# A change to a kernel

A Trainium2 kernel in raw Bass. Each change is traced through the code before it is run; then its result is given, and at the end why.

## The inputs

From the reference program:

~~~python
kernel_name = 'mk_seq_postln_d1_jaxref_r4_f3a9bd'
_drawn_inputs = setup_inputs
def setup_inputs(seed: int=0):
    np.random.seed(seed)
    _w = jnp.asarray
    def _L0_attn_setup():
        import jax, jax.numpy as jnp
        import numpy as np
        B, L, D = (2, 512, 256)
        H = 16
        DH = D // H
        def rope_tables(seq_len, dim):
            inv_freq = 1.0 / 10000.0 ** (jnp.arange(0, dim, 2, dtype=jnp.float32) / dim)
            t = jnp.arange(seq_len, dtype=jnp.float32)
            freqs = jnp.outer(t, inv_freq)
            emb = jnp.concatenate([freqs, freqs], -1)
            return (jnp.cos(emb), jnp.sin(emb))
        def rotate_half(x):
            x1, x2 = (x[..., :x.shape[-1] // 2], x[..., x.shape[-1] // 2:])
            return jnp.concatenate([-x2, x1], axis=-1)
        key = jax.random.key(seed)
        k1, k2, k3 = jax.random.split(key, 3)
        x = jax.random.normal(k1, (B, L, D), dtype=jnp.float32)
        Wqkv = jax.random.normal(k2, (D, 3 * D), dtype=jnp.float32) / np.sqrt(D)
        Wo = jax.random.normal(k3, (D, D), dtype=jnp.float32) / np.sqrt(D)
        return {'x': x, 'Wqkv': Wqkv, 'Wo': Wo}
    _L0_attn_in = _L0_attn_setup()
    def _L0_ffn_setup():
        import jax, jax.numpy as jnp
        import numpy as np
        D, H, O, E, TOPK = (256, 1024, 256, 8, 2)
        B, S = (4, 256)
        key = jax.random.key(seed)
        ks = jax.random.split(key, 12)
        std = 0.02
        return {'hidden_states': jax.random.normal(ks[0], (B, S, D), dtype=jnp.float32), 'norm_weight': jnp.ones((D,), dtype=jnp.float32), 'router_w': jax.random.normal(ks[1], (E, D), dtype=jnp.float32) * std, 'sw1': jax.random.normal(ks[2], (D, H), dtype=jnp.float32) * (1.0 / np.sqrt(D)), 'sb1': jnp.zeros((H,), dtype=jnp.float32), 'sw2': jax.random.normal(ks[3], (H, O), dtype=jnp.float32) * (1.0 / np.sqrt(H)), 'sb2': jnp.zeros((O,), dtype=jnp.float32), 'ew1': jax.random.normal(ks[4], (E, D, H), dtype=jnp.float32) * (1.0 / np.sqrt(D)), 'eb1': jnp.zeros((E, H), dtype=jnp.float32), 'ew2': jax.random.normal(ks[5], (E, H, O), dtype=jnp.float32) * (1.0 / np.sqrt(H)), 'eb2': jnp.zeros((E, O), dtype=jnp.float32)}
    _L0_ffn_in = _L0_ffn_setup()
    _d = {'L0_attn_x': _L0_attn_in['x'], 'L0_attn_Wqkv': _L0_attn_in['Wqkv'], 'L0_attn_Wo': _L0_attn_in['Wo'], 'L0_ffn_norm_weight': _L0_ffn_in['norm_weight'], 'L0_ffn_router_w': _L0_ffn_in['router_w'], 'L0_ffn_sw1': _L0_ffn_in['sw1'], 'L0_ffn_sb1': _L0_ffn_in['sb1'], 'L0_ffn_sw2': _L0_ffn_in['sw2'], 'L0_ffn_sb2': _L0_ffn_in['sb2'], 'L0_ffn_ew1': _L0_ffn_in['ew1'], 'L0_ffn_eb1': _L0_ffn_in['eb1'], 'L0_ffn_ew2': _L0_ffn_in['ew2'], 'L0_ffn_eb2': _L0_ffn_in['eb2']}
    _x0 = _d['L0_attn_x']
    _d['L0_attn_x'] = jax.random.normal(jax.random.fold_in(jax.random.key(seed), 1), (8, 512, 256), dtype=_x0.dtype)
    del _x0
    return _d
def setup_inputs(seed=0):
    import zlib
    import numpy as np
    out = dict(_drawn_inputs(seed))
    spreads = {'L0_ffn_norm_weight': (1.0, 0.2),
     'L0_ffn_sb1': (0.0, 0.1),
     'L0_ffn_sb2': (0.0, 0.1),
     'L0_ffn_eb1': (0.0, 0.1),
     'L0_ffn_eb2': (0.0, 0.1)}
    factors = {}
    for name, (base, spread) in spreads.items():
        noise = np.random.default_rng([zlib.crc32(name.encode()), seed]).standard_normal(out[name].shape)
        drawn = base * np.exp(spread * noise) if base else spread * noise
        out[name] = jnp.asarray(drawn.astype(out[name].dtype))
    for name, factor in factors.items():
        out[name] = (out[name] * factor).astype(out[name].dtype)
    return out
~~~

## The kernel

This version passes the check below. Parts that the changes do not touch are left out, as marked.

~~~python
from contextlib import ExitStack
import concourse.bass as bass
from concourse import mybir
import numpy as np
F32 = mybir.dt.float32
F32R = mybir.dt.float32r
BF16 = mybir.dt.bfloat16
U32 = mybir.dt.uint32
I32 = mybir.dt.int32
ALU = mybir.AluOpType
ACT = mybir.ActivationFunctionType
AX_X = mybir.AxisListType.X
P = 128
HOME = 4
SPARE_ROWS = 6
SPARE = SPARE_ROWS * P
class Program:
    def __init__(self, nc, ctx):
        self.nc, self.ctx = nc, ctx
        self.block = ctx.enter_context(nc.Block())
        self.ended = []
    def after_last(self, eng):
        for s, v in self.ended:
            eng.wait_ge(s, v)
class Steps:
    def __init__(self, pr, ctx, tag):
        self.pr, self.ctx, self.tag = pr, ctx, tag
    def sb(self, name, shape, dt):
        return self.ctx.enter_context(self.pr.nc.sbuf_tensor(f"{self.tag}_{name}", shape, dt))
    def ps(self, name, shape, dt):
# ... lines 31 to 37 stand in the diff
    B = T // L
    NT = L // P
    DC = D // P
# ... lines 41 to 52 left out
    QK_LEAD, V_LEAD = 6, 4
# ... lines 54 to 60 left out
    RING = 4
# ... lines 62 to 65 left out
    with ExitStack() as ctx:
# ... lines 67 to 78 left out
        zeros = zero[:, SPARE_ROWS * row:]
# ... lines 80 to 105 left out
        s_x = [a.sem(f"x_loaded{i}") for i in range(2)]
# ... lines 107 to 110 left out
        s_zero = a.sem("slots_zeroed")
# ... lines 112 to 141 left out
        def wait(eng, it, s, v, per_group):
            if it is None and v <= 0:
                return
            assert v > 0, (v, s)
            eng.wait_ge(s, at(it, v, per_group))
        def groups(eng, period, after_loop=None, passes=PASSES):
# ... lines 148 to 166 left out
        def _(sp):
            x_seq = xT.rearrange("(c p) (b l) -> b p c l", p=P, l=L)
            out_seq = attn_out.rearrange("(b t p) d -> b p t d", t=NT, p=P)
            sp.dma_start(w[:, :, :], Wqkv.rearrange("(c p) n -> p c n", p=P)).then_inc(s_w, 16)
            sp.dma_start(xt[:, 0, :, :], x_seq[0]).then_inc(s_x[0], 16)
            sp.dma_start(cos[:, :, :], rope_cos).then_inc(s_tab, 16)
            sp.dma_start(sin[:, :, :], rope_sin).then_inc(s_tab, 16)
            sp.dma_start(xt[:, 1, :, :], x_seq[1]).then_inc(s_x[1], 16)
            sp.wait_ge(s_init, 5)
            sp.dma_start(blank[:, :, D:].bitcast(U32), spares).then_inc(s_blank, 16)
            slots = slots_x.rearrange("(c r p) d -> c p r d", r=SPARE_ROWS, p=P)
            CHUNKS = slots.shape[0]
# ... lines 179 to 184 stand in the diff
                return seq[bass.ds(b + it * 2, 1)].rearrange("o p a b -> p (o a) b")
            def load_x(b, it):
                wait(sp, it, s_xl, b - 1, 1 / HG)
                sp.dma_start(xt[:, b % 2, :, :], one(x_seq, b, it)).then_inc(s_x[b % 2], 16)
# ... lines 189 to 196 left out
            def period(p, it):
                if (p + QK_LEAD) % NT == 0 and valid((p + QK_LEAD) // NT + 2, B):
                    load_x((p + QK_LEAD) // NT + 2, it)
                if p >= NT and p % NT == 0:
                    store_out(p // NT - 1, it)
# ... lines 202 to 208 stand in the diff
                    for b in range(B - 1):
                        if b >= B - 3:
                            sp.wait_ge(s_ost[b % 2], 16 * (b // 2 + 1))
                        norm.load_attention(sp, attn_out, b)
            sp.wait_ge(s_init, 8)
            groups(sp, period, passes=PASSES - 1)
            for k in range(2):
                sp.wait_ge(s_ost[k], 16 * (B // 2))
            norm.load_attention(sp, attn_out, B - 1)
        @block.gpsimd
        def _(pool):
# ... lines 220 to 239 left out
            def period(p, it):
# ... lines 241 to 245 left out
                if tile >= FILL:
                    wait(pool, it, s_qrd, tile + 1, 1)
                    pool.tensor_tensor(rr[:, :], rc[:, :], rs[:, :], ALU.add).then_inc(s_rr, 1)
# ... lines 249 to 260 left out
        def _(pe):
# ... lines 262 to 290 left out
            QK, OUT, MAX, VALUE = range(4)
            def take_psX(p, use, it):
                if it is not None:
                    last = {QK: (s_vev, p + V_LEAD, 1), OUT: (s_qrd, p + QK_LEAD + 1, 1),
                            MAX: (s_onrm, p, 1), VALUE: (s_mev, p + 2, 1)}[use]
                    wait(pe, it, *last)
# ... lines 297 to 322 left out
            def project(tile, c, it, value):
# ... lines 324 to 329 left out
                rows = slice(t * P, (t + 1) * P)
# ... lines 331 to 335 left out
            def period(p, it):
# ... lines 337 to 358 left out
        def _(act):
            def exps(n, it):
# ... lines 361 to 363 left out
                act.activation(prob[:, n % PR, :], psB[B_BANK[n % U]][:, :], ACT.Exp, scale=SCALE).then_inc(s_exp, 1)
            def copy_head(h, it):
                g = h // G
                wait(act, it, s_tmm, h + 1, G)
                act.activation(qk[0:KR, g % RING, :, h % G, :], psT[0:KR, :, :], ACT.Copy).then_inc(s_tev, 1)
            def copy_out(g, it):
                wait(act, it, s_pv, NT * (g + 1), NT)
                act.activation(oT[:, :], psV[:, :], ACT.Copy).then_inc(s_oev, 1)
            def copy_v(tile, it):
# ... lines 373 to 376 left out
                act.activation(V[:, b % 2, t, :, 0:DH], psX[:, 0:D].rearrange("p (h d) -> p h d", d=DH), ACT.Copy).then_inc(s_vev, 1)
            def spread(tile, it):
# ... lines 379 to 384 left out
                act.activation(k[:, :, 1, :], k[:, :, 4, :], ACT.Copy).then_inc(s_stk, 1)
            def x_hi(b, it):
                v = 16 * (b // 2 + 1)
                act.wait_ge(s_x[b % 2], v if it is None else v + it * 16)
                wait(act, it, s_vmm, NT * (b - 1), 1)
                act.activation(xh[:, b % 2], xt[:, b % 2], ACT.Copy).then_inc(s_xh, 1)
            act.wait_ge(s_w, 16)
            act.activation(wh[:, :, :], w[:, :, :], ACT.Copy).then_inc(s_wh, 1)
# ... lines 393 to 396 left out
            act.activation(qk[96:96 + PIECES, :, 1, :, :], zeros[96:96 + PIECES, 0:L].unsqueeze(1).unsqueeze(1).to_broadcast([PIECES, RING, G, L]),
                           ACT.Copy, bias=1.0).then_inc(s_const, 1)
            def period(p, it):
# ... lines 400 to 416 left out
        def _(dve):
            LINKS = 4
            done = [0]
            def link(ins):
                ins.then_inc(s_dve, 1)
                done[0] += 1
# ... lines 423 to 447 left out
            def norm_out(g, k, it):
# ... lines 449 to 453 left out
                else:
# ... lines 455 to 461 left out
                    dve.tensor_tensor(ob[:, b % 2, :, hg * G * DH:(hg + 1) * G * DH].rearrange("p t (j d) -> p t j d", d=DH),
                                      o[:, :, 0:DH].rearrange("p (t j) d -> p t j d", j=G),
                                      rden[:, :].rearrange("p (t j) -> p t j", j=G).unsqueeze(3).to_broadcast([P, NT, G, DH]),
                                      ALU.mult).then_inc(s_onrm, 1)
            def rope(tile, k, it):
# ... lines 467 to 476 left out
                else:
                    dve.tensor_tensor(heads_of(rs)[:, :, half:], x[:, :, 0:half], table(sin, half, DH), ALU.mult).then_inc(s_qrd, 1)
            def add_turned(tile):
                dve.wait_ge(s_qrd, tile + 1)
                dve.tensor_tensor(rr[:, :], rc[:, :], rs[:, :], ALU.add).then_inc(s_rr, 1)
# ... lines 482 to 507 left out
            def period(p, it):
# ... lines 509 to 532 left out
        pr.ended = [(s_onrm, NG)]
EARLY_BLOCKS = 11
class NormInputs:
    def __init__(self, pr, ctx, T, L, D, E):
        a = Steps(pr, ctx, "pre")
        self.NT, DC = L // P, D // P
        self.acc = a.sb("acc", [P, T // P, D], F32)
# ... lines 540 to 542 left out
        self.s_at = [a.sem(f"attention_loaded{b}") for b in range(T // L)]
# ... lines 544 to 551 left out
    def load_constants(self, sp, x, Wo, norm_w, router_wT):
        x_blk = x.rearrange("(b t p) d -> b p t d", t=self.NT, p=P)
        sp.dma_start(self.wo, Wo.rearrange("(c p) n -> p c n", p=P)).then_inc(self.s_wo, 16)
        sp.dma_start(self.first_x, x_blk[0]).then_inc(self.s_xr[0], 16)
        sp.dma_start(self.rw, router_wT.rearrange("(c p) e -> p c e", p=P)).then_inc(self.s_w, 16)
        sp.dma_start(self.nw, norm_w.partition_broadcast(P)).then_inc(self.s_w, 16)
    def load_attention(self, sp, attn, b):
        src = attn.rearrange("(b t p) d -> b p t d", t=self.NT, p=P)
        sp.dma_start(self.acc[:, b * self.NT:(b + 1) * self.NT, :], src[b]).then_inc(self.s_at[b], 16)
def norm_and_route(pr, x, attn, sw1, sb1c, sw2, sb2, tri, marks, homes, lists, given, m):
    T, D = attn.shape
    DC, NT = D // P, given.NT
    E = m.logits.shape[2]
    rows = lists.rows
    NB = T // (NT * P)
    TILES = NB * NT
    SWP = DC * sw1.shape[1] // 512
    SPLIT_FROM = 6
    QT, RING = 4, 8
    assert TILES % QT == 0
    with ExitStack() as ctx:
# ... lines 573 to 593 left out
        s_y = a.sem("residual_added")
# ... lines 595 to 609 left out
        def _(sp):
            x_blk = x.rearrange("(b t p) d -> b p t d", t=NT, p=P)
            pr.after_last(sp)
            for b in range(NB):
                if b >= 2:
                    sp.wait_ge(s_y, NT * (b - 1))
# ... lines 616 to 627 left out
        def _(pool):
            pr.after_last(pool)
            pool.wait_ge(s_w, 32)
            for i in range(TILES):
                pool.wait_ge(s_x1, i + 1)
                pool.tensor_tensor(rows[:, i, 0:D], m.acc[:, i, :], nw, ALU.mult).then_inc(s_xw, 1)
# ... lines 634 to 649 left out
        def _(pe):
            pr.after_last(pe)
            for slot in range(SLOTS):
                turn, proj, norm, route = stages(slot, (0, 1, 9, 10))
                if turn is not None:
                    i = turn
                    b, t = i // NT, i % NT
                    if t == 0:
                        pe.wait_ge(given.s_at[b], 16)
# ... lines 659 to 663 left out
                if proj is not None:
# ... lines 665 to 668 left out
                    if i >= 2:
                        pe.wait_ge(s_y, i - 1)
# ... lines 671 to 682 left out
                if route is not None:
# ... lines 684 to 687 left out
                    if i % QT == 0 and i >= 2 * QT:
                        pe.wait_ge(s_lcp, i // QT - 1)
# ... lines 690 to 694 left out
        def _(act):
            pr.after_last(act)
            for slot in range(SLOTS):
                turn, scale, norm, route = stages(slot, (0, 8, 9, 10))
                dev, rms = four(slot, 5), four(slot, 6)
                if turn is not None:
# ... lines 701 to 704 left out
                    act.activation(aT[:, i % 2, :], psT[i % 2][:, 0:D], ACT.Copy).then_inc(s_tcp, 1)
                if SPLIT_FROM <= slot < SPLIT_FROM + 4 * SWP and (slot - SPLIT_FROM) % 2 == 0:
                    q = (slot - SPLIT_FROM) // 2
                    act.wait_ge(s_sw, 32)
                    act.activation(m.sw_hi[q // SWP][:, q % SWP, :], sw[q // SWP][:, q % SWP, :], ACT.Copy).then_inc(s_swh, 1)
                if dev is not None:
                    act.wait_ge(s_var, QT * (dev + 1))
# ... lines 712 to 715 left out
                if scale is not None:
                    i = scale
                    act.wait_ge(s_irms, i // QT + 1)
                    act.wait_ge(s_xw, i + 1)
                    act.activation(rows[:, i, 0:D], rows[:, i, 0:D], ACT.Identity, scale=sd[:, i % RING, 3:4]).then_inc(s_row, 1)
                if norm is not None:
                    i = norm
                    act.wait_ge(s_ntr, i + 1)
                    act.activation(m.rowsT[:, :, i * P:(i + 1) * P], psN[i % 2][:, 0:D].rearrange("p (c q) -> p c q", c=DC),
                                   ACT.Copy).then_inc(s_ncp, 1)
                if route is not None and route % QT == QT - 1:
                    q = route // QT
                    act.wait_ge(s_log, route + 1)
                    act.activation(m.logits[:, q * QT:q * QT + QT, :], psL[q % 2][:, 0:QT * E].rearrange("p (t e) -> p t e", e=E),
                                   ACT.Copy).then_inc(s_lcp, 1)
        @block.vector
        def _(dve):
            done = [0]
            def link(ins):
                ins.then_inc(s_dve, 1)
                done[0] += 1
                dve.wait_ge(s_dve, done[0])
            pr.after_last(dve)
            for slot in range(SLOTS):
                proj, scale = stages(slot, (1, 6))
                dev, rms = four(slot, 5), four(slot, 6)
                if scale is not None:
                    i = scale
                    dve.tensor_scalar(m.acc[:, i, :], y[:, i % RING, :], mv[:, i % RING, 0:1], sd[:, i % RING, 1:2],
                                      ALU.subtract, ALU.mult).then_inc(s_x1, 1)
                if proj is not None:
# ... lines 747 to 751 left out
                    dve.tensor_tensor(y[:, i % RING, :], psP[i % 2][:, 0:D], xr[b % 2][:, t, :], ALU.add).then_inc(s_y, 1)
                    dve.wait_ge(s_y, i + 1)
                    link(dve.bn_stats(st[:, i % RING, :], y[:, i % RING, :]))
                    dve.bn_aggr(mv[:, i % RING, :], st[:, i % RING, :]).then_inc(s_var, 1)
                if dev is not None:
                    r = ring(dev)
                    dve.wait_ge(s_sd, dev + 1)
                    link(dve.reciprocal(sd[:, r, 1], sd[:, r, 0]))
                    link(dve.tensor_tensor(ms[:, r, 0], mv[:, r, 1], sd[:, r, 1], ALU.mult))
                    dve.tensor_tensor(ms[:, r, 1], ms[:, r, 0], sd[:, r, 1], ALU.mult).then_inc(s_ms, 1)
# ... lines 762 to 765 left out
        pr.ended = [(s_lcp, TILES // QT), (s_swl, 2 * SWP), (s_sb, 32)]
class DispatchInputs:
    def __init__(self, pr, ctx, marks, T, D):
# ... lines 769 to 781 stand in the diff
        self.k, self.it, self.base = k, it, base
        self.parity = k % 2
        self.n = k if it is None else k + it * 2
# ... lines 785 to 790 left out
    def wait(self, eng, s, per, off):
        v = per * self.k + off
        if self.it is None:
            if v > 0:
                eng.wait_ge(s, v)
        else:
            assert v + 2 * per > 0
            eng.wait_ge(s, v + self.it * (2 * per))
class Shared:
    def __init__(self, a, m, first, buffers=1):
        self.m, self.first, self.buffers = m, first, buffers
        self.DC, self.D = m.rowsT.shape[1], m.acc.shape[2]
# ... lines 803 to 812 left out
        self.up_done = a.sem("up")
# ... lines 814 to 816 left out
        self.added = a.sem("added")
# ... lines 818 to 822 left out
    def rows_hi(self, act, n):
        n.wait(act, self.up_done, self.HC, -self.HC)
        act.activation(self.xh[n.parity][:, :, :], self.rows_of(n), ACT.Copy).then_inc(self.rows_hi_ready, 1)
# ... lines 826 to 829 left out
    def up(self, pe, n, first=0, last=None):
# ... lines 831 to 852 left out
    def hidden_lo(self, eng, n, h):
        n.wait(eng, self.relu_done, self.HC, h + 1)
# ... lines 855 to 857 left out
    def down(self, pe, n, part=0, parts=1):
# ... lines 859 to 861 left out
        if part == 0:
            n.wait(pe, self.added, 1, -1)
        for step in range(part * steps, (part + 1) * steps):
# ... lines 865 to 867 left out
            ps, rows = self.psD[n.parity][:, r, :], slice(r * P, (r + 1) * P)
# ... lines 869 to 873 left out
    def add(self, dve, n):
        n.wait(dve, self.down_done, 1, 1)
        acc = self.m.acc[:, bass.ds(n.n * 2 + self.first, 2), :]
        dve.tensor_tensor(acc, self.psD[n.parity][:, :, :], acc, ALU.add).then_inc(self.added, 1)
def shared_and_dispatch(pr, slots_x, lists, weights, m):
    TILES, E = m.logits.shape[1], m.logits.shape[2]
# ... lines 880 to 884 left out
    LT = m.list_tile
    NL = m.tile_expert.shape[1]
    MOST = TILES * P // LT
    with ExitStack() as ctx:
        a = Steps(pr, ctx, "shr")
        trs, mk, home, rows = lists.trs, lists.mk, lists.home, lists.rows
        ones = a.sb("ones", [P, P], F32)
        prb = a.sb("prb", [P, TILES, E], F32)
        key = a.sb("key", [P, TILES, E], F32)
        oh = a.sb("oh", [P, 2, TILES, E], F32)
        both = a.sb("both", [P, TILES, E], F32)
# ... lines 896 to 901 stand in the diff
        nb = a.sb("nb", [P, E], F32)
        cb = a.sb("cb", [P, E], F32)
        base = a.sb("base", [P, E], F32)
        pos = a.sb("pos", [P, TILES, E], F32)
        spot = a.sb("spot", [P, 2, TILES], F32)
        past = a.sb("past", [P, NL, E], F32)
        tef = a.sb("tef", [P, NL], F32)
# ... lines 909 to 911 left out
        s_k, s_home = lists.s_k, lists.s_home
        s_put = a.sem("homes_put")
        s_sig = a.sem("probabilities")
# ... lines 915 to 920 stand in the diff
        s_dve = a.sem("vector_chain")
        rev = mk[:, 0:E]
        thr = mk[:, E:E + MOST]
        idx = mk[:, E + MOST:E + MOST + NL]
        first = mk[:, E + MOST + NL:E + MOST + NL + TILES]
        assert mk.shape[1] == E + MOST + NL + TILES
# ... lines 927 to 932 left out
        def run(eng, blocks):
# ... lines 934 to 965 left out
        def _(dve):
            done = [0]
            def link(ins):
                ins.then_inc(s_dve, 1)
                done[0] += 1
                dve.wait_ge(s_dve, done[0])
# ... lines 972 to 975 left out
            def pick(k):
                link(dve.reduce_max(top[:, k, :], prb[:, :, :], AX_X))
                link(dve.tensor_tensor(key[:, :, :], prb[:, :, :], over_experts(top[:, k, :]), ALU.is_equal))
                link(dve.tensor_tensor(key[:, :, :], key[:, :, :], over_tiles(rev), ALU.mult))
                link(dve.reduce_max(kt[:, :], key[:, :, :], AX_X))
                link(dve.tensor_tensor(oh[:, k, :, :], key[:, :, :], over_experts(kt[:, :]), ALU.is_equal))
            def choose():
                dve.wait_ge(s_k, 32)
                dve.wait_ge(s_sig, 1)
                link(dve.memset(ones[:, :], 1.0))
                pick(0)
                link(dve.scalar_tensor_tensor(prb[:, :, :].rearrange("p t e -> p (t e)"), oh[:, 0, :, :].rearrange("p t e -> p (t e)"),
                                              -2.0, prb[:, :, :].rearrange("p t e -> p (t e)"), ALU.mult, ALU.add))
                pick(1)
                dve.tensor_tensor(both[:, :, :], oh[:, 0, :, :], oh[:, 1, :, :], ALU.add).then_inc(s_both, 1)
# ... lines 991 to 997 stand in the diff
                for e in range(E):
                    link(dve.tensor_tensor_scan(cum[:, e, :], first, tot[:, e, :], 0.0, ALU.mult, ALU.add))
                link(dve.tensor_tensor(over[:, :, :], cum[:, :, TILES - 1:TILES].to_broadcast([P, E, MOST]),
                                       thr.unsqueeze(1).to_broadcast([P, E, MOST]), ALU.is_gt))
                link(dve.reduce_sum(nb[:, :], over[:, :, :], AX_X))
                link(dve.tensor_tensor_scan(cb[:, :], first[:, 0:E], nb[:, :], 0.0, ALU.mult, ALU.add))
                link(dve.tensor_tensor(base[:, :], cb[:, :], nb[:, :], ALU.subtract))
                link(dve.tensor_scalar(base[:, :], base[:, :], float(LT), None, ALU.mult))
                link(dve.tensor_tensor(cum[:, :, :], cum[:, :, :], tot[:, :, :], ALU.subtract))
                link(dve.tensor_tensor(pos[:, :, :], psR[:, 0:TILES * E].rearrange("p (t e) -> p t e", e=E),
                                       cum[:, :, :].rearrange("p e t -> p t e"), ALU.add))
                link(dve.tensor_tensor(pos[:, :, :], pos[:, :, :], over_tiles(base[:, :]), ALU.add))
# ... lines 1010 to 1012 left out
                dve.tensor_copy(m.slot[:, :, :], spot[:, :, :]).then_inc(s_slot, 1)
# ... lines 1014 to 1018 left out
            def add_bias(n, j):
                n.wait(dve, shared.added, 1, -1 if j == 0 else 0)
                some = m.acc[:, bass.ds(n.n * 4 + (2 * j - 8), 2), :]
                dve.tensor_tensor(some, some, m.sb2[:, :].unsqueeze(1).to_broadcast([P, 2, m.sb2.shape[1]]), ALU.add).then_inc(s_bias, 1)
# ... lines 1023 to 1049 left out
            shared.add(dve, Nth(NB - 1))
        @block.gpsimd
        def _(pool):
# ... lines 1053 to 1055 left out
                    shared.hidden_lo(pool, Nth(n), h)
            D = m.acc.shape[2]
            pool.memset(rows[:, :, D:], 0.0).then_inc(s_put, 1)
# ... lines 1059 to 1073 stand in the diff
                        pool.wait_ge(s_sc[i % 2], landed)
                    pool.indirect_dma_start(slots_x, bass.IndirectOffsetOnAxis(ap=m.slot[:, k, i:i + 1], axis=0),
                                            rows[:, i, :], None).then_inc(s_sc[i % 2], 16)
        pr.ended = [(shared.added, NB)]
        return [(s, TILES * 16) for s in s_sc]
class ExpertWeights:
    def __init__(self, pr, ctx, ew1, eb1c, ew2, eb2):
        a = Steps(pr, ctx, "ew")
        E, D, HID = ew1.shape
        self.last = E - 1
# ... lines 1084 to 1103 left out
    def load_b2(self, sp, k, e):
        sp.dma_start(self.b2[:, k, :], self.sources[3][bass.ds(e, 1), :].to_broadcast([P, self.b2.shape[2]])).then_inc(self.s_b2[k], 16)
    def load_first(self, sp, m):
        e = sp.value_load(m.tile_expert[0:1, 0:1], min_val=0, max_val=self.last)
        for load in (self.load_w1, self.load_b1, self.load_w2, self.load_b2):
            load(sp, 0, e)
def experts(pr, slots_x, weights, sent, ident, spare, rows_y, m):
    w1, w2, b1, b2 = weights.w1, weights.w2, weights.b1, weights.b2
    s_w1, s_w2, s_b1, s_b2 = weights.s_w1, weights.s_w2, weights.s_b1, weights.s_b2
    D, HID = rows_y.shape[1], w1[0].shape[2]
    DC, HC = D // P, HID // P
    LT = m.list_tile
    NL = m.tile_expert.shape[1]
    RT = LT // P
    WP = HC // 2
    assert NL % 2 == 1 and RT * D == 512 and DC * LT == 512
# ... lines 1120 to 1125 stand in the diff
        w2l = a.sb("w2l", [P, HC, D], F32R)
        xs = spare[:, 0:2 * RT * slots_x.shape[1]].rearrange("p (k r d) -> p k r d", k=2, r=RT)
        w1h = a.sb("w1h", [P, DC, HID], F32R)
# ... lines 1129 to 1135 left out
        psD = [a.ps(f"psD{i}", [P, RT, D], F32) for i in range(2)]
        s_x = [a.sem(f"rows_loaded{i}") for i in range(2)]
        s_tr = a.sem("rows_turned")
        s_home = a.sem("homes_kept")
        s_xh, s_xl = a.sem("rows_hi"), a.sem("rows_lo")
        s_w1h, s_w1l = a.sem("w1_hi"), a.sem("w1_lo")
        s_w2h, s_w2l = a.sem("w2_hi"), a.sem("w2_lo")
        s_up = a.sem("up")
        s_rel = a.sem("relu")
# ... lines 1145 to 1151 stand in the diff
        def w2_piece(t, q):
            return t[:, 2 * q:2 * q + 2, :]
        class Tile:
            def __init__(self, n, it=None, step=2):
                self.n, self.it, self.step = n, it, step
                self.k = n % 2
                self.j = n if it is None else n + it * step
            def plus(self, d):
                return Tile(self.n + d, self.it, self.step)
            def exists(self):
                return self.it is not None or 0 <= self.n < NL
            def wait(self, eng, s, per_tile, off):
                v = per_tile * self.n + off
                if self.it is None:
                    if v > 0:
                        eng.wait_ge(s, v)
                else:
                    assert v > 0
                    eng.wait_ge(s, v + self.it * (self.step * per_tile))
            def wait_pair(self, eng, s, per_use, uses):
                v = per_use * (self.n // 2 + uses)
                if self.it is None:
                    if v > 0:
                        eng.wait_ge(s[self.k], v)
                else:
                    assert v > 0
                    eng.wait_ge(s[self.k], v + self.it * (self.step // 2 * per_use))
        block = pr.block
        @block.sync
        def _(sp):
# ... lines 1182 to 1184 left out
            def expert_of(t):
                return sp.value_load(m.tile_expert[0:1, bass.ds(t.j, 1)], min_val=0, max_val=weights.last)
            def step(t):
                late, out = t.plus(-1), t.plus(-3)
                if out.exists() and not (out.it is None and out.n == 0):
                    out.wait(sp, s_y, 1, -1)
# ... lines 1191 to 1196 stand in the diff
                        t.wait(sp, s_w1l, WP, -WP)
                        weights.load_w1(sp, t.k, expert_of(t))
                if late.exists() and not (late.it is None and late.n == 0):
# ... lines 1200 to 1204 left out
            for n in range(5):
                step(Tile(n))
            with sp.Fori(0, (NL - 5) // 2) as it:
# ... lines 1208 to 1212 left out
        def periods(eng, period, step=2):
            passes = (LAST - FIRST) // step
            for n in range(-1, FIRST):
                period(Tile(n))
            with eng.Fori(0, passes) as it:
                for n in range(FIRST, FIRST + step):
                    period(Tile(n, it, step))
            for n in range(FIRST + passes * step, NL):
                period(Tile(n))
        @block.gpsimd
        def _(pool):
            pr.after_last(pool)
            def w2_lo(t, q):
                t.wait(pool, s_w2h, WP, q + 1)
                pool.tensor_tensor(w2_piece(w2l, q), w2_piece(w2[t.k], q), w2_piece(w2h, q).bitcast(F32),
                                   ALU.subtract).then_inc(s_w2l, 1)
# ... lines 1229 to 1235 stand in the diff
                was, up, ahead = t.plus(-1), t.plus(1), t.plus(2)
                for q in range(WP):
# ... lines 1238 to 1256 stand in the diff
            pr.after_last(pe)
            def turn(t):
                t.wait_pair(pe, s_x, 16, 1)
                t.wait(pe, s_xl, 1, 0)
                for c in range(DC):
                    for r in range(RT):
                        ins = pe.transpose(psT[:, c, r * P:(r + 1) * P], xs[:, t.k, r, c * P:(c + 1) * P], ident[:, :])
                ins.then_inc(s_tr, 1)
            def down(t, h):
                if h == 0:
                    t.wait(pe, s_y, 1, -1)
# ... lines 1268 to 1270 left out
                for r in range(RT):
                    ps, rows = psD[t.k][:, r, :], slice(r * P, (r + 1) * P)
# ... lines 1273 to 1277 left out
            def up(t, h):
# ... lines 1279 to 1290 left out
            def period(t):
                nxt, ahead = t.plus(1), t.plus(2)
# ... lines 1293 to 1302 left out
        def _(act):
            def rows_hi(t):
                t.wait(act, s_tr, 1, 1)
                t.wait(act, s_up, HC, -HC)
                act.activation(xh[:, t.k], psT[:, :, :], ACT.Copy).then_inc(s_xh, 1)
            def w1_hi(t, q):
# ... lines 1309 to 1311 left out
                act.activation(w1_piece(w1h, q), w1_piece(w1[t.k], q), ACT.Copy).then_inc(s_w1h, 1)
            def w2_hi(t, q):
# ... lines 1314 to 1316 left out
                act.activation(w2_piece(w2h, q), w2_piece(w2[t.k], q), ACT.Copy).then_inc(s_w2h, 1)
            def relu(t, q):
                if q == 0:
                    t.wait_pair(act, s_b1, 16, 1)
                t.wait(act, s_up, HC, 2 * q + 2)
# ... lines 1322 to 1334 stand in the diff
                        w2_hi(up, q)
            pr.after_last(act)
# ... lines 1337 to 1343 stand in the diff
                t.wait(dve, s_xh, 1, 1)
                dve.tensor_tensor(xl[:, t.k], psT[:, :, :], xh[:, t.k].bitcast(F32), ALU.subtract).then_inc(s_xl, 1)
            def w1_lo(t, q):
# ... lines 1347 to 1356 left out
            def output(t):
                t.wait_pair(dve, s_b2, 16, 1)
                t.wait_pair(dve, s_st, 16 * RT, 0)
                t.wait(dve, s_dn, 1, 1)
                dve.tensor_tensor(ys[:, t.k], psD[t.k][:, :, :], b2[:, t.k, :].unsqueeze(1).to_broadcast([P, RT, D]),
                                  ALU.add).then_inc(s_y, 1)
            def period(t):
                was, up, ahead = t.plus(-1), t.plus(1), t.plus(2)
                for q in range(WP):
                    if up.exists():
                        hidden_hi(up, q)
                    if q == 0 and was.exists():
                        output(was)
                    if q >= 1 and ahead.exists():
                        w1_lo(ahead, q - 1)
                    if up.exists():
                        hidden_lo(up, q)
                    if q == 1 and ahead.exists():
                        rows_lo(ahead)
                if ahead.exists():
                    w1_lo(ahead, WP - 1)
            pr.after_last(dve)
            for q in range(WP):
                w1_lo(Tile(0), q)
# ... lines 1381 to 1387 stand in the diff
    TILES = T // P
    R, QT, RQ = 8, 2, 6
    QUADS = TILES // QT
    NB = TILES // 2 - m.early_blocks
    LAG = m.sb1.shape[1] // 2
# ... lines 1393 to 1399 stand in the diff
        mv = a.sb("mv", [P, R, 2], F32)
        sd = a.sb("sd", [P, R, 3], F32)
        shared = Shared(a, m, 2 * m.early_blocks, buffers=2)
        s_g = [a.sem(f"outputs_loaded{i}") for i in range(RQ)]
# ... lines 1404 to 1408 left out
        s_y = a.sem("summed")
        s_st = [a.sem(f"stored{i}") for i in range(R)]
        s_dve = a.sem("vector_chain")
        block = pr.block
# ... lines 1413 to 1419 stand in the diff
                n, h = divmod(2 * (slot - 1), shared.HC)
                if n == 1 and h == 0:
                    pool.wait_ge(shared.lo_ready, shared.HC)
# ... lines 1423 to 1426 left out
        def _(dve):
            done = [0]
            def link(ins):
                ins.then_inc(s_dve, 1)
                done[0] += 1
                dve.wait_ge(s_dve, done[0])
            pr.after_last(dve)
            shared.rows_lo(dve, Nth(0))
            for slot in range(LAG + TILES + 2):
# ... lines 1436 to 1438 left out
                if LAG <= slot < LAG + TILES:
                    i = slot - LAG
                    r = i % R
                    wait_outputs(dve, i)
                    if i >= R:
# ... lines 1444 to 1452 stand in the diff
                if slot >= LAG + 2:
                    j = slot - LAG - 2
                    r = j % R
                    dve.wait_ge(s_sd, j + 1)
                    link(dve.reciprocal(sd[:, r, 1:2], sd[:, r, 0:1]))
                    dve.scalar_tensor_tensor(sd[:, r, 2:3], mv[:, r, 0:1], -1.0, sd[:, r, 1:2], ALU.mult, ALU.mult).then_inc(s_nm, 1)
# ... lines 1459 to 1461 left out
                if h == 0 and 2 <= n <= NB + 1:
                    shared.add(dve, Nth(n - 2))
# ... lines 1464 to 1472 left out
        def _(act):
            shared.rows_hi(act, Nth(0))
            for slot in range(LAG + TILES + 3):
# ... lines 1476 to 1485 left out
                if slot - LAG >= 3:
# ... lines 1487 to 1489 left out
                    if j >= R:
                        act.wait_ge(s_st[r], 16 * (j // R))
# ... lines 1492 to 1506 stand in the diff
                q = (i - 1) // QT + RQ
                if i >= 1 and (i - 1) % QT == QT - 1 and q < QUADS:
                    load(q)
                sp.wait_ge(s_o, i + 1)
                sp.dma_start(out[i * P:(i + 1) * P, :], o[:, i % R, :]).then_inc(s_st[i % R], 16)
            for r in range(R):
                sp.wait_ge(s_st[r], 16 * (TILES // R))
class Carried:
    def __init__(self, pr, ctx, acc, T, D, E, HID, list_tile):
        a = Steps(pr, ctx, "all")
        n = T // P
# ... lines 1518 to 1520 left out
        self.acc = acc
# ... lines 1522 to 1533 left out
                else:
                    self.sw2_lo = v
        self.first_hi, self.first_lo = (a.sb(f"first_{part}", [P, D // P, 2 * P], F32R) for part in ("hi", "lo"))
# ... lines 1537 to 1543 stand in the diff
          ew1, eb1c, ew2, eb2, tri, marks, homes, spares, out):
    T, D = x.shape
    E = ew1.shape[0]
    LT = 256
# ... lines 1548 to 1558 stand in the diff
            with ExitStack() as until_sent:
                lists = DispatchInputs(pr, until_sent, marks, T, D)
                norm_and_route(pr, x, attn, sw1, sb1c, sw2, sb2, tri, marks, homes, lists, given, m)
                sent = shared_and_dispatch(pr, slots_x, lists, weights, m)
            experts(pr, slots_x, weights, sent, given.ident, given.spare, rows_y, m)
        combine(pr, rows_y, given, out, m)
def kernel(L0_attn_x, L0_attn_Wqkv, L0_attn_Wo, L0_ffn_norm_weight, L0_ffn_router_w, L0_ffn_sw1, L0_ffn_sb1,
# ... lines 1566 to 1568 left out
    x = np.asarray(L0_attn_x)
    B, L, D = x.shape
    T = B * L
    x2 = np.ascontiguousarray(x.reshape(T, D))
    E, _, HID = L0_ffn_ew1.shape
    DH, LT = 16, 256
    inv = (1.0 / np.float32(10000.0) ** (np.arange(0, DH, 2, dtype=np.float32) / np.float32(DH))).astype(np.float32)
    angles = np.outer(np.arange(L, dtype=np.float32), inv).astype(np.float32)
    angles = np.concatenate([angles, angles], -1)
    signs = np.where(np.arange(DH) < DH // 2, -1.0, 1.0).astype(np.float32)
    def by_tile(t):
        return np.ascontiguousarray(t.astype(np.float32).reshape(L // P, P, DH).transpose(1, 0, 2))
    tri = np.triu(np.ones((P, P), np.float32), 1)
    lists = (2 * T + E * (LT - 1)) // LT
    marks = np.concatenate([
# ... lines 1584 to 1590 stand in the diff
        "x": x2,
        "xT": np.ascontiguousarray(x2.T),
        "Wqkv": np.asarray(L0_attn_Wqkv),
        "rope_cos": by_tile(np.cos(angles)),
        "rope_sin": by_tile(np.sin(angles) * signs),
        "Wo": np.asarray(L0_attn_Wo),
        "norm_w": np.asarray(L0_ffn_norm_weight),
        "router_wT": np.ascontiguousarray(np.asarray(L0_ffn_router_w).T),
        "sw1": np.asarray(L0_ffn_sw1),
        "sb1c": np.ascontiguousarray(np.asarray(L0_ffn_sb1).reshape(HID // P, P).T),
        "sw2": np.asarray(L0_ffn_sw2),
        "sb2": np.asarray(L0_ffn_sb2),
# ... lines 1603 to 1617 left out
~~~

## The check

Each version is built for the chip and then run in the instruction-level simulator with its race detector on. The run must end, and the outputs must be finite and agree with the reference within bounds. A version can fail by a data race, a semaphore race, a deadlock, NaN or inf, wrong values, a read of memory that it has not written, or a refusal by the build. The simulator fills memory that was never written with NaN and refuses most reads of bytes that still belong to an earlier tile. The race detector takes semaphore waits and drains, with what follows from them, as order. Queue order serves between TensorE's matmuls and transposes, except in the row-tile case below; on another engine it does not order a compute instruction's write after an earlier compute instruction's read, whatever the distance. It also counts as data races, when nothing orders them, two engines on one PSUM bank and 32-partition quadrant, reads included; two matmuls from different row tiles of one tiling mode into one bank and quadrant; and two Pool instructions in which different Q7 cores both read or both write the same 16 partitions, the cores being counted from each operand's start partition. A wait on an engine's compute instruction covers its earlier compute instructions. Most reads of SBUF or PSUM bytes last written under another tensor's name are refused, padding included.

## Change 1, to the kernel above

~~~diff
--- before.py
+++ after.py
@@ -31,7 +31,7 @@
         return self.ctx.enter_context(self.pr.nc.psum_tensor(f"{self.tag}_{name}", shape, dt))
     def sem(self, name):
         return self.pr.ctx.enter_context(self.pr.nc.semaphore(f"{self.tag}_{name}"))
-def attention(pr, x, xT, Wqkv, rope_cos, rope_sin, Wo, norm_w, router_wT, spares, attn_out, slots_x, norm):
+def attention(pr, x, xT, Wqkv, rope_cos, rope_sin, Wo, norm_w, router_wT, spares, attn_out, slots_x, rows_y, norm):
     D, T = xT.shape
     DH, L = rope_cos.shape[2], P * rope_cos.shape[1]
     H = D // DH
@@ -179,6 +179,11 @@
             sp.wait_ge(s_blank, 16)
             for c in range(CHUNKS):
                 sp.dma_start(slots[c], blank).then_inc(s_zero, 16)
+            sums = rows_y.rearrange("(p r) d -> p (r d)", p=P)
+            SUMS = range(0, sums.shape[1], zeros.shape[1])
+            for c in SUMS:
+                n = min(zeros.shape[1], sums.shape[1] - c)
+                sp.dma_start(sums[:, c:c + n], zeros[:, 0:n]).then_inc(s_zero, 16)
             def one(seq, b, it):
                 if it is None:
                     return seq[b]
@@ -202,7 +207,7 @@
                 if valid(p + 1, NG):
                     place_max(p + 1, it)
                 if p == NG - NT + 1:
-                    sp.wait_ge(s_zero, 16 * CHUNKS)
+                    sp.wait_ge(s_zero, 16 * (CHUNKS + len(SUMS)))
                     sp.wait_ge(s_const, 2)
                     sp.wait_ge(s_xl, B)
                     norm.load_constants(sp, x, Wo, norm_w, router_wT)
@@ -769,13 +774,13 @@
         a = Steps(pr, ctx, "sent")
         self.trs = a.sb("trs", [P, P], F32)
         self.mk = a.sb("mk", [P, marks.shape[1]], F32)
-        self.home = a.sb("home", [P, 2, T // P], U32)
+        self.home = a.sb("home", [P, T // P], U32)
         self.rows = a.sb("rows", [P, T // P, D + HOME], F32)
         self.s_k = a.sem("constants")
         self.s_home = a.sem("homes_loaded")
     def load(self, sp, tri, marks, homes):
         sp.dma_start(self.mk[:, :], marks).then_inc(self.s_k, 16)
-        sp.dma_start(self.home[:, :, :], homes[:, SPARE // P:].rearrange("p (k t) -> p k t", k=2)).then_inc(self.s_home, 16)
+        sp.dma_start(self.home[:, :], homes[:, SPARE // P:]).then_inc(self.s_home, 16)
         sp.dma_start(self.trs[:, :], tri).then_inc(self.s_k, 16)
 class Nth:
     def __init__(self, k, it=None, base=0):
@@ -896,6 +901,7 @@
         top = a.sb("top", [P, 2, TILES], F32)
         kt = a.sb("kt", [P, TILES], F32)
         den = a.sb("den", [P, TILES], F32)
+        gate = a.sb("gate", [P, 2, TILES], F32)
         tot = a.sb("tot", [P, E, TILES], F32)
         cum = a.sb("cum", [P, E, TILES], F32)
         over = a.sb("over", [P, E, MOST], F32)
@@ -915,6 +921,7 @@
         s_both = a.sem("experts_marked")
         s_rank = a.sem("ranks")
         s_bias = a.sem("bias_added")
+        s_gate = a.sem("gates")
         s_slot = a.sem("slots")
         s_tile = a.sem("tile_experts")
         s_sc = [a.sem(f"rows_scattered{i}") for i in range(2)]
@@ -991,7 +998,7 @@
                 link(dve.tensor_tensor(den[:, :], top[:, 0, :], top[:, 1, :], ALU.add))
                 link(dve.tensor_scalar(den[:, :], den[:, :], 1e-6, None, ALU.add))
                 link(dve.reciprocal(den[:, :], den[:, :]))
-                link(dve.tensor_tensor(m.gate[:, :, :], top[:, :, :], den[:, :].unsqueeze(1).to_broadcast([P, 2, TILES]), ALU.mult))
+                dve.tensor_tensor(gate[:, :, :], top[:, :, :], den[:, :].unsqueeze(1).to_broadcast([P, 2, TILES]), ALU.mult).then_inc(s_gate, 1)
             def place():
                 dve.wait_ge(s_rank, 1)
                 link(dve.tensor_copy(tot[:, :, :], psC[:, 0:TILES * E].rearrange("p (t e) -> p e t", e=E)))
@@ -1059,15 +1066,16 @@
             pool.wait_ge(s_home, 16)
             pool.wait_ge(s_put, 1)
             per_sem = TILES // 2 * 16
+            pool.tensor_copy(rows[:, :, D].bitcast(U32), home[:, :]).then_inc(s_put, 1)
+            pool.wait_ge(s_gate, 1)
             for k in range(2):
-                if k == 0:
-                    pool.tensor_copy(rows[:, :, D].bitcast(U32), home[:, k, :]).then_inc(s_put, 1)
-                    pool.wait_ge(s_slot, 1)
-                else:
+                if k == 1:
                     for j in range(2):
                         pool.wait_ge(s_sc[j], per_sem)
-                    pool.tensor_copy(rows[:, :, D].bitcast(U32), home[:, k, :]).then_inc(s_put, 1)
-                pool.wait_ge(s_put, k + 2)
+                pool.tensor_copy(rows[:, :, D + 1], gate[:, k, :]).then_inc(s_put, 1)
+                pool.wait_ge(s_put, k + 3)
+                if k == 0:
+                    pool.wait_ge(s_slot, 1)
                 for i in range(TILES):
                     landed = k * per_sem + 16 * (i // 2)
                     if landed:
@@ -1120,6 +1128,7 @@
     with ExitStack() as ctx:
         a = Steps(pr, ctx, "exp")
         home = a.sb("home", [P, 4, RT], U32)
+        gate = a.sb("gate", [P, 4, RT], F32)
         ys = a.sb("ys", [P, 2, RT, D], F32)
         weights.add_second(a)
         w2h = a.sb("w2h", [P, HC, D], F32R)
@@ -1145,7 +1154,9 @@
         s_hh, s_hl = a.sem("hidden_hi"), a.sem("hidden_lo")
         s_dn = a.sem("down")
         s_y = a.sem("outputs")
-        s_st = [a.sem(f"stored{i}") for i in range(2)]
+        s_gate = a.sem("gates_kept")
+        s_yg = a.sem("outputs_gated")
+        s_st = [a.sem(f"added{i}") for i in range(2)]
         x_tile = slots_x.rearrange("(n r p) d -> n p r d", r=RT, p=P)
         def w1_piece(t, q):
             return t[:, :, q * 2 * P:(q + 1) * 2 * P]
@@ -1191,6 +1202,7 @@
                     weights.load_b2(sp, out.k, expert_of(out))
                 if t.exists():
                     t.wait(sp, s_xl, 1, -1)
+                    t.wait(sp, s_gate, 1, -1)
                     t.wait(sp, s_home, 1, -1)
                     sp.dma_start(xs[:, t.k], x_tile[bass.ds(t.j, 1)].rearrange("o p r d -> p (o r) d")).then_inc(s_x[t.k], 16)
                     if not (t.it is None and t.n == 0):
@@ -1229,7 +1241,11 @@
             def scatter(t):
                 for r in range(RT):
                     pool.indirect_dma_start(rows_y, bass.IndirectOffsetOnAxis(ap=home[:, t.n % 4, r:r + 1], axis=0),
-                                            ys[:, t.k, r, :], None).then_inc(s_st[t.k], 16)
+                                            ys[:, t.k, r, :], None, compute_op=ALU.add).then_inc(s_st[t.k], 16)
+            def may_scatter(t):
+                t.wait(pool, s_yg, RT, RT)
+                if t.plus(-1).exists():
+                    t.plus(-1).wait_pair(pool, s_st, 16 * RT, 1)
             def keep_home(t):
                 pool.tensor_copy(home[:, t.n % 4, :], xs[:, t.k, :, D].bitcast(U32)).then_inc(s_home, 1)
             def period(t):
@@ -1238,19 +1254,19 @@
                     if q == 0 and ahead.exists():
                         ahead.wait_pair(pool, s_x, 16, 1)
                         ahead.wait_pair(pool, s_st, 16 * RT, -1)
-                    if q == 1 and was.exists():
-                        was.wait(pool, s_y, 1, 1)
+                    if q == 2 and was.exists():
+                        may_scatter(was)
                     if up.exists():
                         w2_lo(up, q)
                     if q == 0 and ahead.exists():
                         keep_home(ahead)
-                    if q == 1 and was.exists():
+                    if q == 2 and was.exists():
                         scatter(was)
             Tile(0).wait_pair(pool, s_x, 16, 1)
             keep_home(Tile(0))
             periods(pool, period, 4)
             last = Tile(NL - 1)
-            last.wait(pool, s_y, 1, 1)
+            may_scatter(last)
             scatter(last)
         @block.tensor
         def _(pe):
@@ -1322,13 +1338,25 @@
                 for i in range(2):
                     h = 2 * q + i
                     act.activation(psU[q][:, i, :], psU[q][:, i, :], ACT.Relu, bias=b1[:, t.k, h:h + 1]).then_inc(s_rel, 1)
+            def keep_gate(t):
+                t.wait_pair(act, s_x, 16, 1)
+                t.wait(act, s_yg, RT, -3 * RT)
+                act.activation(gate[:, t.n % 4, :], xs[:, t.k, :, D + 1], ACT.Copy).then_inc(s_gate, 1)
+            def weigh(t):
+                t.wait(act, s_y, 1, 1)
+                t.wait(act, s_gate, 1, 1)
+                for r in range(RT):
+                    act.activation(ys[:, t.k, r, :], ys[:, t.k, r, :], ACT.Identity, scale=gate[:, t.n % 4, r:r + 1]).then_inc(s_yg, 1)
             def period(t):
-                up, ahead = t.plus(1), t.plus(2)
+                was, up, ahead = t.plus(-1), t.plus(1), t.plus(2)
                 for q in range(WP):
                     if up.exists():
                         relu(up, q)
                     if q == 1 and ahead.exists():
                         rows_hi(ahead)
+                        keep_gate(ahead)
+                    if q == 1 and was.exists():
+                        weigh(was)
                     if ahead.exists():
                         w1_hi(ahead, q)
                     if up.exists():
@@ -1337,7 +1365,9 @@
             for q in range(WP):
                 w1_hi(Tile(0), q)
             rows_hi(Tile(0))
-            periods(act, period)
+            keep_gate(Tile(0))
+            periods(act, period, 4)
+            weigh(Tile(NL - 1))
         @block.vector
         def _(dve):
             def rows_lo(t):
@@ -1381,7 +1411,7 @@
             rows_lo(Tile(0))
             periods(dve, period)
             output(Tile(NL - 1))
-        pr.ended = [(s_y, NL)]
+        pr.ended = [(s_yg, RT * NL)]
         m.landed = [(s_st[k], 16 * RT * ((NL + 1 - k) // 2)) for k in range(2)]
 def combine(pr, rows_y, given, out, m):
     T, D = out.shape
@@ -1393,7 +1423,7 @@
     with ExitStack() as ctx:
         a = Steps(pr, ctx, "out")
         eps = given.eps
-        g = a.sb("g", [P, RQ, 2, QT, D], F32)
+        g = a.sb("g", [P, RQ, QT, D], F32)
         y = a.sb("y", [P, R, D], F32)
         o = a.sb("o", [P, R, D], F32)
         st = a.sb("st", [P, R, 6], F32)
@@ -1413,7 +1443,7 @@
         def wait_outputs(eng, i):
             q = i // QT
             if i % QT == 0:
-                eng.wait_ge(s_g[q % RQ], 32 * (q // RQ + 1))
+                eng.wait_ge(s_g[q % RQ], 16 * (q // RQ + 1))
         @block.gpsimd
         def _(pool):
             for slot in range(TILES + 2):
@@ -1444,9 +1474,7 @@
                         dve.wait_ge(s_o, i - R + 1)
                     if i >= shared.first:
                         Nth((i - shared.first) // 2).wait(dve, shared.added, 1, 1)
-                    here = g[:, i // QT % RQ, :, i % QT, :]
-                    link(dve.scalar_tensor_tensor(y[:, r, :], here[:, 0, :], m.gate[:, 0, i:i + 1], m.acc[:, i, :], ALU.mult, ALU.add))
-                    dve.scalar_tensor_tensor(y[:, r, :], here[:, 1, :], m.gate[:, 1, i:i + 1], y[:, r, :], ALU.mult, ALU.add).then_inc(s_y, 1)
+                    dve.tensor_tensor(y[:, r, :], g[:, i // QT % RQ, i % QT, :], m.acc[:, i, :], ALU.add).then_inc(s_y, 1)
                     dve.wait_ge(s_y, i + 1)
                     link(dve.bn_stats(st[:, r, :], y[:, r, :]))
                     dve.bn_aggr(mv[:, r, :], st[:, r, :]).then_inc(s_var, 1)
@@ -1492,15 +1520,14 @@
                     act.activation(o[:, r, :], y[:, r, :], ACT.Identity, bias=sd[:, r, 2:3], scale=sd[:, r, 1:2]).then_inc(s_o, 1)
         @block.sync
         def _(sp):
-            y_quad = rows_y[SPARE:].rearrange("(k q t p) d -> k q p t d", k=2, t=QT, p=P)
+            y_quad = rows_y[SPARE:].rearrange("(q t p) d -> q p t d", t=QT, p=P)
             pr.after_last(sp)
             for landed in m.landed:
                 sp.wait_ge(*landed)
             def load(q):
                 if q >= RQ:
                     sp.wait_ge(s_y, QT * (q - RQ + 1))
-                for k in range(2):
-                    sp.dma_start(g[:, q % RQ, k], y_quad[k, q]).then_inc(s_g[q % RQ], 16)
+                sp.dma_start(g[:, q % RQ], y_quad[q]).then_inc(s_g[q % RQ], 16)
             for q in range(RQ):
                 load(q)
             for i in range(TILES):
@@ -1537,7 +1564,6 @@
         self.sb1 = a.sb("sb1", [P, HID // P], F32)
         self.sb2 = a.sb("sb2", [P, D], F32)
         self.logits = a.sb("logits", [P, n, E], F32)
-        self.gate = a.sb("gate", [P, 2, n], F32)
         self.slot = a.sb("slot", [P, 2, n], U32)
         self.tile_expert = a.sb("tile_expert", [P, lists], I32)
 def layer(nc, x, xT, Wqkv, rope_cos, rope_sin, Wo, norm_w, router_wT, sw1, sb1c, sw2, sb2,
@@ -1548,11 +1574,11 @@
     slots = (2 * T + E * (LT - 1)) // LT * LT
     attn = nc.dram_tensor("attn_rows", (T, D), F32, kind="Internal").ap()
     slots_x = nc.dram_tensor("slots_x", (slots, D + HOME), F32, kind="Internal").ap()
-    rows_y = nc.dram_tensor("rows_y", (SPARE + 2 * T, D), F32, kind="Internal").ap()
+    rows_y = nc.dram_tensor("rows_y", (SPARE + T, D), F32, kind="Internal").ap()
     with ExitStack() as ctx:
         pr = Program(nc, ctx)
         given = NormInputs(pr, ctx, T, P * rope_cos.shape[1], D, E)
-        attention(pr, x, xT, Wqkv, rope_cos, rope_sin, Wo, norm_w, router_wT, spares, attn, slots_x, given)
+        attention(pr, x, xT, Wqkv, rope_cos, rope_sin, Wo, norm_w, router_wT, spares, attn, slots_x, rows_y, given)
         m = Carried(pr, ctx, given.acc, T, D, E, sw1.shape[1], LT)
         with ExitStack() as until_used:
             weights = ExpertWeights(pr, until_used, ew1, eb1c, ew2, eb2)
@@ -1584,7 +1610,7 @@
         np.arange(E, 0, -1), LT * np.arange(T // LT), np.arange(lists), np.arange(T // P) > 0,
     ]).astype(np.float32)
     marks = np.ascontiguousarray(np.broadcast_to(marks, (P, marks.size)))
-    homes = np.ascontiguousarray(np.arange(SPARE + 2 * T, dtype=np.uint32).reshape(-1, P).T)
+    homes = np.ascontiguousarray(np.arange(SPARE + T, dtype=np.uint32).reshape(-1, P).T)
     spares = np.zeros((P, SPARE_ROWS, HOME), np.uint32)
     spares[:, :, 0] = np.arange(SPARE).reshape(SPARE_ROWS, P).T
     arrays = {
~~~

### Trace

1. Hunks in order.
 - `attention` takes `rows_y`. SP adds zeroing DMAs from `zeros`, and the `s_zero` target becomes `16 * (CHUNKS + len(SUMS))`.
 - `DispatchInputs.home` shrinks to [P, 32].
 - `shr` gains a local `gate` [P, 2, 32] and `s_gate`. The DVE gate product is no longer a `link`.
 - Pool writes home once into column D and the gate per k into column D+1; the `s_put` targets shift.
 - `exp` gains `gate` [P, 4, 2], `s_gate` and `s_yg`, and `s_st` is renamed. SP waits on `s_gate` before it reuses `xs`.
 - The scatter becomes an accumulate, guarded by `may_scatter`, at q 2. ACT adds `keep_gate` and `weigh` with step 4. `ended` uses `s_yg`.
 - `combine`: `g` is halved, waits are 16 per quad, and there is one add. `m.gate` is gone, `rows_y` has SPARE + T rows, and `homes` matches.

2. Zeroing. `rows_y` has 768 + 4096 = 4864 rows, which is 38 rows per partition or 9728 floats. `range(0, 9728, width)` with `min` covers the remainder. Do these zeros land before the first accumulate? SP waits for `16 * (CHUNKS + len(SUMS))`, CHUNKS being 9984 / 768 = 13, and only then calls `load_constants`. Pool in the norm phase waits `s_w` 32, whose DMAs are issued after that wait. The order holds. The memset of `zeros` and its width are left out.

3. Dispatch counts. The memset takes `s_put` to 1, the home copy to 2, the gate copy for k=0 to 3 (wait 3), and for k=1 to 4 (wait 4). The k=1 copy follows both `s_sc[j]` waits at 16·16 = 256. At k=1, i=0, `landed` is 256, and at i=31 it is 496. The column D+1 write is therefore ordered against the scatters that read `rows`. Padding slots carry zero in column D+1 from `spares`.

4. Uniqueness under accumulate. A list tile belongs to one expert, and a token's two experts differ, so a real home appears once per DMA. Spare homes repeat every 768 slots, so 128 aligned slots are distinct. Across tiles, `may_scatter(t)` waits for t-1: for t=1, `s_st[0]` at 32·(0+1) = 32; for t=38, `s_st[1]` at 32·(18+1) = 608. The Trainium skill's DMA page says that an accumulate needs the earlier DMA's semaphore, and that wait supplies it. The two scatters of one tile name disjoint rows. The accumulate is issued from Pool, the engine that page requires.

5. Expert ring. `keep_gate(t)` reuses slot t%4 after `s_yg` reaches 2·(t-3), which is exactly the weighing of t-4. `weigh` waits `s_y` t+1 and `s_gate` t+1. SP reloads `xs` for t after `s_gate` t-1, meaning tiles 0 to t-2. Loop assertions: the passing `ahead.wait_pair(..., -1)` needs FIRST ≥ 2, and then `keep_gate` in the loop has v = 2·(FIRST-1) > 0, and `may_scatter` reaches n ≥ 0. ACT with step 4 keeps `t.n % 4` constant per unrolled position.

6. Could `weigh(was)` at ACT q=1 deadlock? It needs `output(was)`, which DVE issues at q=0 of the same period after `hidden_hi(up, 0)`. That needs relu q=0, already issued by ACT. Down of `was` appears to belong to the previous period, though the PE period is left out. Pool's q=2 wait follows ACT q=1. No cycle shows.

7. Combine. `g` is now 6·2·256·4 = 12288 bytes, so `y` and `o` may lie where `ys` was. Does the last scatter still read `ys`? SP waits `m.landed` before loading `g`, and DVE writes `y` only after `s_g`. ACT now ends with `weigh(NL-1)`, and Pool with a wait for `s_yg` 78, so neither enters early. The new 16-per-quad waits match one DMA per quad.

8. New tensor lifetime in the dispatch phase: Pool now reads `shr` `gate` at k=1, late, after 32 scatters have landed. Before, `m.gate` lived in `Carried`, and Pool's late accesses touched only `lists`. Who may overwrite `shr` `gate` when the phase ends? The phase publishes `pr.ended = [(shared.added, NB)]`, a DVE count. Pool's printed `hidden_lo` calls precede its scatter loop, and the loop itself has only waits and scatters, so `added` shows no dependency on the k=1 gate copy.

9. Addresses, counted from the start shared by `sent` and `exp` (both follow `ew`). `sent`: `trs` 512, `mk` 95·4 = 380 or about 384, `home` 128, `rows` 32·260·4 = 33280, total about 34304. In `shr` before `gate`: `ones` 512, `prb` 1024, `key` 1024, `oh` 2048, `both` 1024, `top` 256, `kt` 128, `den` 128, sum 6144. So `gate` is at about 40448 to 40704. In `exp`: `home` 32, `gate` 32, `ys` 4096, `add_second` presumably one w1 and one w2 at 8192 each, `w2h` 8192, `w2l` 8192; `w1h` then runs from about 36928 to 45120. It covers the `shr` `gate`. The offset, about 3520 bytes, is column 880 of c=0, in piece q=3. The body of `add_second` is left out; a further 2 KiB of biases would still leave the overlap.

10. Is the write to `w1h` ordered after the read? ACT runs `pr.after_last(act)` and then `w1_hi(Tile(0), q)` for q 0 to 3. Its own waits are left out; by the weights' use they concern the w1 load, issued from `load_first` once `tile_expert` is known, and earlier use of `w1h`. Neither depends on Pool's gate copies. `sent` guards the row loads, whereas this write precedes `rows_hi(Tile(0))`, the first ACT step needing them. In the passing layout `w1h` began past the end of `rows`, so the in-flight scatters did not matter. The new `gate` lies beyond `rows`, among buffers protected only by `added`. Nothing printed orders Pool's `tensor_copy(rows[:, :, D + 1], gate[:, 1, :])` before ACT's write.

11. Weighing. Accumulation, zeroing, gate ring and combine counts close. The open place is the reuse of `shr` `gate` by `w1h`, an unordered read against a later write that a race detector reports whatever the timing. It rests on the layout sum and the hidden `w1_hi` waits. The forecast is a data race at the start of the expert phase.

Verdict before the run: it fails with a data race (chance of passing: 27 in 100).

### Result

The version failed with a data race.

~~~text
RaceCondition: Single-core race (core 0)
WRITE(exp_w1h) without proper synchronization with prior op READ(shr_gate) which is Pool instruction #204, but this WRITE is only synchronized with Pool instructions through #201.
Prior Instruction I-8347 :  PL TensorCopy wait:S[shr_gates]>=1 out=[dt.float32@sent_rows_set+257:[[8320, 128], [260, 32]]] in=[dt.float32@shr_gate_set:[[64, 128], [1, 32]]]  update:S[shr_homes_put]++1
Current Instruction I-10166 : ACT Activation out=[dt.float32r@exp_w1h_set+768:[[2048, 128], [1024, 2], [1, 256]]] in=[dt.float32@ew_w1_0_set+768:[[2048, 128], [1024, 2], [1, 256]], 0, 1, 0] func=ActivationFunctionType.Copy  update:S[exp_w1_hi]++1
~~~

## Trying a fix

Steps 8 to 10 found this: `exp_w1h` at +768 is piece q=3. The `shr_gate` read, Pool #204, prints no offset, so it is the k=0 copy; the k=1 copy is equally exposed. `pr.ended` must count both, which `s_put` reaching 4 does.

~~~diff
--- before.py
+++ after.py
@@ -1083,5 +1083,5 @@
                     pool.indirect_dma_start(slots_x, bass.IndirectOffsetOnAxis(ap=m.slot[:, k, i:i + 1], axis=0),
                                             rows[:, i, :], None).then_inc(s_sc[i % 2], 16)
-        pr.ended = [(shared.added, NB)]
+        pr.ended = [(shared.added, NB), (s_put, 4)]
         return [(s, TILES * 16) for s in s_sc]
 class ExpertWeights:
~~~

Memset, home copy and two gate copies bring `s_put` to exactly 4. ACT's `after_last` then orders its `w1h` writes after both reads. The fourth count needs only the k=0 scatters, which need nothing from the expert phase, so no cycle arises; space is unchanged. The remaining risk is a fault hidden so far in the accumulating scatters, the gate ring or the shifted layout of `combine`; their printed counts close, so a pass is likely. Chance of passing: 83 in 100.

The patched version passed the check.

The run confirms that `(s_put, 4)` closes the race; the patched version was not run on a chip. It cures the fault but orders more than needed: every engine calling `after_last` there waits for the k=0 scatters, which gives up their overlap with ACT's first `w1_hi`. "`pr.ended` must count both" is too strong: keeping `gate` in a scope that outlives the expert phase would also do. No printed line shows a second place to mend.

## Why change 1 failed

Bytes that compute instructions read and the next phase overwrites need an order that follows the last read of them: a wait or an explicit drain, with what follows from them. That rule comes from the message and the check. Before the change the gate lay in `Carried`, which outlives the expert phase, so `w1h` could not take its bytes. The Trainium skill's overview calls unsynchronised access by independent engines a real hazard, so a chip could put a wrong gate in a row (not run).

The trace in hindsight. The forecast was right. Steps 8 to 10 decided it: a new `shr` buffer read by Pool, an ending count that covers DVE, and an offset inside `w1h` piece q=3.

Step 8 is false in "Pool's late accesses touched only `lists`": the scatters also read `m.slot`, which lies in `Carried`. Its "the loop itself has only waits and scatters" holds for the loop over `i` alone: the loop over `k` also holds the gate copies.

Steps 8 and 10 follow the copy of `gate[:, 1, :]`; the copy reported is the k=0 one, so the gap opens before the first scatter. Recounted, 34304 and 40448 stand; 36928 and column 880 follow from step 9's guess of `add_second`, and the message confirms only piece q=3.

Step 9 guessed the body of `add_second`, and step 10 the waits of `w1_hi`; the result settles both the overlap and the missing order. Step 6 rested on the left-out PE period. The patched version keeps those waits and ends, so no deadlock lay there.

To carry over. When a change makes another engine read a phase-scoped buffer, work out which next-phase tensor takes those bytes, and check that the counts the phase publishes, or another wait before that tensor's write, cover that engine's last read.
